# A change to a kernel

A Trainium2 kernel in raw Bass. Each change is traced through the code before it is run; then its result is given, and at the end why.

## The inputs

From the reference program:

~~~python
kernel_name = 'mk_adaln_ffn_d2_seqx_r8_63d281'
~~~

The reference program's inputs, by name, type and shape:

~~~text
x: float32 [64, 32, 512]
itok_B_3_7: int32 [64]
itok_Bx16_0_63: int32 [64, 16]
itok_B_207_1644: int32 [64]
L0_cond_weight: float32 [8, 512, 512]
L0_ffn_base_W: float32 [512, 512]
L0_ffn_router_W: float32 [8, 512]
L0_ffn_lora_A: float32 [8, 512, 16]
L0_ffn_lora_B: float32 [8, 16, 512]
L1_cond_Wq: float32 [4096, 512]
L1_cond_Wk: float32 [1024, 512]
L1_cond_Wv: float32 [1024, 512]
L1_cond_Wo: float32 [512, 4096]
L1_cond_q_norm_w: float32 [128]
L1_cond_k_norm_w: float32 [128]
L1_cond_k_cache: float32 [64, 32, 8, 128]
L1_cond_v_cache: float32 [64, 32, 8, 128]
L1_ffn_codebook: float32 [8192, 8]
L1_ffn_idx_gate: int32 [1376, 64]
L1_ffn_idx_up: int32 [1376, 64]
L1_ffn_idx_down: int32 [512, 172]
~~~

## The kernel

This version passes the check below. Parts that the changes do not touch are left out, as marked.

~~~python
from contextlib import ExitStack
import concourse.bass as bass
from concourse import mybir
F32 = mybir.dt.float32
F32R = mybir.dt.float32r
I32 = mybir.dt.int32
ALU = mybir.AluOpType
ACT = mybir.ActivationFunctionType
AX = mybir.AxisListType
PE_, DVE_, SP_ = mybir.EngineType.PE, mybir.EngineType.DVE, mybir.EngineType.SP
P = 128
S = 32
TB = P // S
D = 512
KC = D // P
NE, RANK = 8, 16
NHALF = 2
PG = 16
PSZ = 32
L = PG * PSZ
HD = 128
REP = 4
HK2 = 4
HQ2 = REP * HK2
QKV = (HQ2 + 2 * HK2) * P
NP = TB * HK2
BIG = 1e30
SCALE = HD ** -0.5
EPS = 1e-6
MAGIC = 12582912.0
TWO_PI = 6.283185307179586
# ... lines 32 to 34 left out
RSQRT_BITS = 1597463007.0
ROPE_UNITS = 5
ROPE_OPS = 4 * ROPE_UNITS + 13 + 2
CHUNK = 43
RED_OPS = 1 + TB + 1 + 1 + 2 + 3 + 1
TAB_OPS = RED_OPS + 3 + 8
RT_OPS = 13
SN_AT = 12
def adaln_ffn_kernel(nc, x, ids, table, seqlens, w_cond, base_w, router_w, lora_a, lora_b,
                     wq, wk, wv, wo, qnw, knw, k_cache, v_cache, codebook, idx_all,
                     con_a, con_b, out):
    NB = x.shape[0]
    NT = NB * S // P
    NPAGES = k_cache.shape[0]
    NID = w_cond.shape[0]
    NG = idx_all.shape[1]
    CW = codebook.shape[1]
    I = NG * P * CW // (3 * D)
    NI = -(-I // P)
    ILAST = I - (NI - 1) * P
    ROUNDS = NG // CHUNK // 2
    assert NB * S == NT * P and NG % (2 * CHUNK) == 0
    GT = 4
    NGRP = NT // GT
    x_t = x.rearrange("(t b) s d -> t (b s) d", b=TB)
    out_t = out.rearrange("(t b) s d -> t (b s) d", b=TB)
    x1_d = nc.dram_tensor("x1_d", (NT, P, D), F32).ap()
    x1t_d = nc.dram_tensor("x1t_d", (NT + 1, P, D), F32).ap()
    tab_d = nc.dram_tensor("tab_d", (NT + 1, P, 4 * HD), F32).ap()
    qkv_d = nc.dram_tensor("qkv_d", (NT + 1, P, QKV), F32).ap()
    a_d = nc.dram_tensor("a_d", (NT, P, D), F32).ap()
    w_d = nc.dram_tensor("w_d", (P, NG * CW), F32).ap()
    with ExitStack() as ctx:
        def sem(name):
            return ctx.enter_context(nc.semaphore(name))
        bank = [ctx.enter_context(nc.psum_tensor(f"bank{i}", [P, 512], F32)) for i in range(8)]
        base = (nc.sbuf_base + 63) // 64 * 64
        at = [base]
        def sb(name, shape, dt=F32):
            t = nc.alloc_sbuf_tensor_at(name, shape, dt, offset=at[0])
            n = 4
            for s in shape[1:]:
                n *= s
            at[0] += (n + 31) // 32 * 32
            return t
# ... lines 80 to 86 left out
        nat_at = at[0] - 4 * 2048
        phase_at = at[0]
# ... lines 89 to 120 left out
        wgt = sb("wgt", [P, NE])
        end0 = at[0]
        at[0] = phase_at
        wqs = sb("wqs", [P, 2, KC, HQ2 * HD], F32R)
        wkvs = sb("wkvs", [P, 2, KC, 2 * HK2 * HD], F32R)
        xt = [sb(f"xt{i}", [P, KC, P]) for i in range(2)]
        xs2 = [sb(f"xs2_{i}", [P, 2, KC, P], F32R) for i in range(2)]
        tab = [sb(f"tab{i}", [P, 4, HD]) for i in range(2)]
        qn = sb("qn", [P, ROPE_UNITS, REP, HD])
        qb = sb("qb", [P, REP, HD])
        qkf = [sb(f"qkf{i}", [P, ROPE_UNITS, REP, HD]) for i in range(2)]
        proj = [sb(f"proj{i}", [P, QKV]) for i in range(2)]
        ssq = [sb(f"ssq{i}", [P, 20]) for i in range(2)]
        xs = sb("xs", [P, 20])
        xh = sb("xh", [P, 20])
        yy = sb("yy", [P, 20])
        y2 = sb("y2", [P, 20])
        y3 = sb("y3", [P, 20])
        yi = sb("yi", [P, 20], I32)
        end1 = at[0]
        at[0] = nat_at
        ots = sb("ots", [P, 2, HQ2, P], F32R)
        wots = sb("wots", [P, 2, HQ2, D], F32R)
        ktall = sb("ktall", [P, NPAGES, HK2, PSZ])
# ... lines 145 to 148 left out
        pz = sb("pz", [P, TB, HK2, P])
        pnt = sb("pnt", [P, HK2, P])
        sn = [sb(f"sn{i}", [P, NP, S]) for i in range(2)]
        qkv = [sb(f"qkv{i}", [P, QKV]) for i in range(2)]
        on = sb("on", [P, HK2, HD])
        an = sb("an", [P, D])
        mask = sb("mask", [P, L])
# ... lines 156 to 160 left out
        rinv = sb("rinv", [P, NP])
        end1 = max(end1, at[0])
        at[0] = phase_at
        wgt_t = [sb(f"w{n}t", [P, KC, I]) for n in "gu"]
        wdt = sb("wdt", [P, NI, D])
        an4 = sb("an4", [P, GT, D])
        at4 = sb("at4", [P, KC, GT * P])
        ht = sb("ht", [P, NI, GT * P])
        sg = [sb(f"sg{i}", [P, GT * P]) for i in range(2)]
        x1b = [sb(f"x1b{i}", [P, D]) for i in range(2)]
        ob = [sb(f"ob{i}", [P, D]) for i in range(2)]
        assert max(end0, end1, at[0]) <= 229344, (end0, end1, at[0])
        c_ld = sem("c_ld")
        c2_ld = sem("c2_ld")
        nat_full = [sem(f"nat_full{j}") for j in range(4)]
        prep_tr = [sem(f"prep_tr{j}") for j in range(4)]
        prep_ev = [sem(f"prep_ev{j}") for j in range(4)]
        phase = sem("phase")
        gate = {e: sem(f"gate_{e}") for e in ("pool", "act", "dve", "sp", "pe")}
# ... lines 180 to 199 left out
        prep_hi = sem("prep_hi")
        unit_mm, unit_cp, unit_ev = sem("unit_mm"), sem("unit_cp"), sem("unit_ev")
        rope = sem("rope")
        pe_v, v_ev = sem("pe_v"), sem("v_ev")
        pe_tb, tb_ev = sem("pe_tb"), sem("tb_ev")
        proj_st = [sem(f"proj_st{i}") for i in range(2)]
        pad_st = sem("pad_st")
# ... lines 207 to 218 left out
        gi_ld = [sem(f"gi_ld{u}") for u in range(2)]
        gat = [sem(f"gat{u}") for u in range(2)]
        g_st = [sem(f"g_st{u}") for u in range(2)]
        an_ld, pe_at, at_ev = sem("an_ld"), sem("pe_at"), sem("at_ev")
        pe_gu, silu, hm = sem("pe_gu"), sem("silu"), sem("hm")
        pe_dn, out_add = sem("pe_dn"), sem("out_add")
        x1b_ld = [sem(f"x1b_ld{i}") for i in range(2)]
        o_st = [sem(f"o_st{i}") for i in range(2)]
        R_BASE = NID
        R_HALF = NID + 1
        HALF_ROUNDS = 4 + 1 + 1 + 4 + NPAGES // 16
        R_FFN = R_HALF + NHALF * HALF_ROUNDS
        def regs(engine, ap):
            return nc.values_load_multi_w_load_instructions(
                ap, engines=[engine], min_val=0, max_val=63,
                skip_runtime_bounds_check_because="they index a table of 64 pages or fewer")[1]
        def cols(j):
            return bank[j][:].rearrange("p (k c) -> p k c", k=4)
        def cond_dst(i, j):
            return wt_all[:, bass.ds(i, 1), :, j * P:(j + 1) * P].rearrange("p a k c -> p (a k) c"), cols(j)
        def base_dst(j):
            return w_base[:, :, j * P:(j + 1) * P], cols(j)
        def wq_dst(i, j, part):
            return wqs[:, part, :, bass.ds(i * 512 + j * P, P)], cols(j)
        def kv_dst(v, j, part):
            return wkvs[:, part, :, v * 512 + j * P:v * 512 + (j + 1) * P], cols(j)
        def wo_dst(i, j, part):
            return wots[:, part, bass.ds(i * 4 + j, 1), :].rearrange("p a d -> p (a d)"), bank[j][:]
        def qt_of(buf):
            return buf[:, 0:HQ2 * P].rearrange("p (b h r s) -> p b h r s", b=TB, h=HK2, r=REP)
        def kt_of(buf):
            return buf[:, HQ2 * P:(HQ2 + HK2) * P]
        def v_of(buf):
            return buf[:, (HQ2 + HK2) * P:QKV]
        def each_tile(engine, tile):
            tile(0, 0, 0, True, False)
            with engine.Fori(0, NT // 2 - 1) as i:
                tile(i * 2 + 1, i, 1, False, False)
                tile(i * 2 + 2, i + 1, 0, False, False)
            tile(NT - 1, NT // 2 - 1, 1, False, True)
        def each_tile_2(engine, tile):
            tile(0, 0, 0, True, False)
            tile(1, 0, 1, False, False)
            with engine.Fori(1, NT // 2 - 1) as i:
                tile(i * 2, i, 0, False, False)
                tile(i * 2 + 1, i, 1, False, False)
            tile(NT - 2, NT // 2 - 1, 0, False, False)
            tile(NT - 1, NT // 2 - 1, 1, False, True)
        SPLITS = 10
        LOADS = (NT // 2 + 1, NT // 2)
        def kt_dst(i, j):
            return (ktall[:, bass.ds(i * 16 + j * 4, 4)].rearrange("p g h s -> p h g s"),
                    bank[j][:].rearrange("p (h g s) -> p h g s", h=HK2, g=4))
        def ffn_dst(u):
            m, c = divmod(u, NI)
            n = P if c < NI - 1 else ILAST
            if m < 2:
                return wgt_t[m][:, :, c * P:c * P + n], cols(u % 4)[:, :, 0:n]
            return wdt[0:n, c, :], bank[u % 4][0:n, :]
        def xtz_diag(b):
            return xtz[:, :, b * (P + S):b * (P + S) + S]
        block = ctx.enter_context(nc.Block())
        @block.sync
        def _(sp):
            def nat_round(rnd, srcs, whole=False):
                for j, (dst, src) in enumerate(srcs):
                    if not (isinstance(rnd, int) and rnd == 0):
                        sp.wait_ge(prep_tr[3 if whole else j], rnd)
                    sp.dma_start(dst, src).then_inc(nat_full[j], 16)
            sp.dma_start(ident[:], con_a[:, 0:P]).then_inc(c_ld, 16)
            nat_round(0, [(nat[j][:], w_cond[0, j * P:(j + 1) * P, :]) for j in range(4)])
# ... lines 290 to 336 left out
            with sp.Fori(0, NHALF) as h:
                sp.drain().then_inc(phase, 1)
                sp.wait_ge(phase, 8 * h + 4)
                sp.sem_inc(gate["sp"], 1)
# ... lines 341 to 345 left out
                def xt_load(t, par):
                    sp.dma_start(xt[par][:].rearrange("p k c -> p (k c)"),
                                 x1t_d[bass.ds(t, 1)].rearrange("a p d -> (a p) d")).then_inc(xt_ld[par], 16)
                def tab_load(t, par):
                    sp.dma_start(tab[par][:].rearrange("p k c -> p (k c)"),
                                 tab_d[bass.ds(t, 1)].rearrange("a p d -> (a p) d")).then_inc(tab_ld[par], 16)
                def proj_store(t, par):
                    sp.dma_start(qkv_d[bass.ds(t, 1)].rearrange("a p d -> (a p) d"), proj[par][:]).then_inc(proj_st[par], 16)
                for t in range(2):
                    xt_load(t, t)
                    tab_load(t, t)
                def project(t, n, par, first, last):
                    g = h * NT + t
                    if not last:
                        sp.wait_ge(xs_lo, g + 1)
                        sp.sem_inc(gate["sp"], 1)
                        xt_load(t + 2, par)
                        sp.wait_ge(rope, g * ROPE_OPS + 4 * ROPE_UNITS)
                        sp.sem_inc(gate["sp"], 1)
                        tab_load(t + 2, par)
                    if not first:
                        sp.wait_ge(tb_ev, g * ROPE_UNITS + 2)
                        sp.sem_inc(gate["sp"], 1)
                        proj_store(t - 1, 1 - par)
                each_tile_2(sp, project)
                sp.wait_ge(tb_ev, (h + 1) * (NT * ROPE_UNITS) + 2)
                sp.sem_inc(gate["sp"], 1)
                proj_store(NT - 1, 1)
                sp.dma_start(qkv_d[NT], proj[1][:]).then_inc(pad_st, 16)
                for par in range(2):
                    sp.wait_ge(proj_st[par], (h + 1) * (16 * (NT // 2)))
                    sp.sem_inc(gate["sp"], 1)
                sp.wait_ge(pad_st, (h + 1) * 16)
                sp.sem_inc(gate["sp"], 1)
                sp.wait_ge(xt_ld[0], (h + 1) * (16 * LOADS[0]))
                sp.sem_inc(gate["sp"], 1)
                sp.wait_ge(tab_ld[0], (h + 1) * (16 * LOADS[0]))
                sp.sem_inc(gate["sp"], 1)
                sp.drain().then_inc(phase, 1)
                sp.wait_ge(phase, 8 * h + 8)
                sp.sem_inc(gate["sp"], 1)
# ... lines 387 to 393 left out
                def v_load(n, par):
                    pg = regs(SP_, pages[0:1, bass.ds(n * PG, PG)])
                    for j in range(PG):
                        q = j % 4
                        sp.dma_start(vg[par][PSZ * q:PSZ * (q + 1), j // 4, :],
                                     v_cache[bass.ds(pg[j], 1), :, bass.ds(h * HK2, HK2), :]
                                     .rearrange("a s h d -> (a s) (h d)")).then_inc(v_ld[par], 16)
                def qkv_load(t, par):
                    sp.dma_start(qkv[par][:], qkv_d[bass.ds(t, 1)].rearrange("a p d -> (a p) d")).then_inc(qkv_ld[par], 16)
                qkv_load(0, 0)
                qkv_load(1, 1)
                v_load(0, 0)
                v_load(1, 1)
                def sum_load(t):
                    sp.wait_ge(a_st, (h * NT + t + 1) * 16)
                    sp.sem_inc(gate["sp"], 1)
                    sp.dma_start(an[:], a_d[bass.ds(t, 1)].rearrange("a p d -> (a p) d")).then_inc(a_ld, 16)
                def sum_store(t):
                    sp.wait_ge(op_ev, h * NT + t + 1)
                    sp.sem_inc(gate["sp"], 1)
                    sp.dma_start(a_d[bass.ds(t, 1)].rearrange("a p d -> (a p) d"), an[:]).then_inc(a_st, 16)
# ... lines 415 to 421 left out
                            sp.sem_inc(gate["sp"], 1)
# ... lines 423 to 431 left out
                sp.sem_inc(gate["sp"], 1)
            sp.drain().then_inc(phase, 1)
            sp.wait_ge(phase, 8 * NHALF + 4)
            sp.wait_ge(a_st, 16 * (NHALF * NT + 1))
            for u in range(2):
                sp.wait_ge(g_st[u], 16 * ROUNDS)
# ... lines 438 to 440 left out
            for u in range(3 * NI):
                m, c = divmod(u, NI)
                n = P if c < NI - 1 else ILAST
                r, j = R_FFN + u // 4, u % 4
                sp.wait_ge(prep_tr[j], r)
                if m < 2:
                    sp.dma_start(nat[j][0:n, :], wrow[m][c * P:c * P + n, :]).then_inc(nat_full[j], 16)
# ... lines 448 to 450 left out
            def an_load(n):
                sp.dma_start(an4[:], a_d[bass.ds(n * GT, GT)].rearrange("t p d -> p t d")).then_inc(an_ld, 16)
            an_load(0)
            def group(n, last):
                if not last:
                    sp.wait_ge(pe_at, (n + 1) * 4)
                    an_load(n + 1)
                for i in range(GT):
                    sp.wait_ge(out_add, n * GT + i + 1)
                    sp.dma_start(x1b[i % 2][:], x1_d[bass.ds(n * GT + i, 1)].rearrange("a p d -> (a p) d")).then_inc(x1b_ld[i % 2], 16)
                    if i >= 1:
                        sp.wait_ge(out_add, n * GT + i + 2)
                        sp.dma_start(out_t[bass.ds(n * GT + i - 1, 1)].rearrange("a p d -> (a p) d"), ob[(i - 1) % 2][:]).then_inc(o_st[(i - 1) % 2], 16)
                sp.wait_ge(out_add, n * GT + GT + 2)
                sp.dma_start(out_t[bass.ds(n * GT + GT - 1, 1)].rearrange("a p d -> (a p) d"), ob[(GT - 1) % 2][:]).then_inc(o_st[(GT - 1) % 2], 16)
            with sp.Fori(0, NGRP - 1) as n:
                group(n, False)
# ... lines 468 to 472 left out
            def load_numbers(r, u):
                pool.dma_start(gidx[u][:], idx_all[:, bass.ds((r * 2 + u) * CHUNK, CHUNK)]).then_inc(gi_ld[u], 16)
            def store(r, u, more):
                pool.wait_ge(gat[u], (r + 1) * (16 * CHUNK))
                pool.sem_inc(gate["pool"], 1)
                pool.dma_start(w_d[:, bass.ds((r * 2 + u) * (CHUNK * CW), CHUNK * CW)],
                               stage[u][:].rearrange("p n c -> p (n c)")).then_inc(g_st[u], 16)
                if more:
                    load_numbers(r + 1, u)
# ... lines 482 to 505 left out
        def _(act):
            def copy(dst, src):
                return nc.scalar.activation(dst, src, ACT.Copy)
            def prep(rnd, dst):
                for j in (0, 2):
                    act.wait_ge(prep_tr[j], rnd + 1)
                    act.sem_inc(gate["act"], 1)
                    o, i = dst(j)
                    copy(o, i).then_inc(prep_ev[j], 1)
            def prep_high(rnd, dst):
                for j in range(4):
                    act.wait_ge(prep_tr[j], rnd + 1)
                    act.sem_inc(gate["act"], 1)
                    o, i = dst(j)
                    copy(o, i).then_inc(prep_hi, 1)
# ... lines 521 to 533 left out
            def l0(t, cond, nxt, prev):
# ... lines 535 to 537 left out
                if cond:
                    act.wait_ge(pe_cond, t + 1)
                    copy(cn[:], bank[1][:]).then_inc(c_ev, 1)
                if nxt:
                    act.wait_ge(pe_xt, t + 2)
# ... lines 543 to 545 left out
                if prev:
                    act.wait_ge(pe_mt, t)
                    copy(mt[:], bank[5][:, 0:P]).then_inc(mt_ev, 1)
                if cond:
                    act.wait_ge(pe_ct, t + 1)
                    copy(ct[:], bank[2][:]).then_inc(ct_ev, 1)
                if prev:
                    act.wait_ge(pe_x1t, t)
                    if not isinstance(t, int) or t > 1:
                        act.wait_ge(x1t_st, (t - 1) * 16)
                    copy(x1t[:], bank[6][:]).then_inc(x1t_ev, 1)
            l0(0, True, True, False)
            l0(1, True, True, True)
# ... lines 559 to 562 left out
            with act.Fori(0, NHALF) as h:
# ... lines 564 to 571 left out
                def x_high(t, n, par):
                    act.wait_ge(xt_ld[par], (h * LOADS[par] + n + 1) * 16)
                    copy(xs2[par][:, 0], xt[par][:]).then_inc(xs_hi, 1)
                def unit(g, par, u, first):
                    act.wait_ge(unit_mm, g * ROPE_UNITS + u + 1)
                    if not first:
                        act.wait_ge(rope, g * ROPE_OPS + (4 * u + 3 - ROPE_OPS))
                    act.sem_inc(gate["act"], 1)
                    copy(qn[:, u].rearrange("p r d -> p (r d)"), bank[u][:]).then_inc(unit_cp, 1)
                    act.wait_ge(unit_cp, g * ROPE_UNITS + u + 1)
                    for i in range(REP):
                        ins = nc.scalar.activation(bank[u][:, i * HD:(i + 1) * HD], bank[u][:, i * HD:(i + 1) * HD], ACT.Square,
                                                   scale=HD ** -0.5, accum_out=ssq[par][:, 4 * u + i:4 * u + i + 1])
                    ins.then_inc(unit_ev, 1)
                def transposed(g, par, q):
                    act.wait_ge(pe_tb, g * ROPE_UNITS + q + 1)
                    src = bank[6 + (par + q) % 2]
                    if q < 4:
                        copy(qt_of(proj[par])[:, :, q], src[:].rearrange("p (r b s) -> p b r s", r=REP, b=TB)).then_inc(tb_ev, 1)
                    else:
                        copy(kt_of(proj[par]), src[:]).then_inc(tb_ev, 1)
                x_high(0, 0, 0)
                def project(t, n, par, first, last):
                    g = h * NT + t
                    for u in range(ROPE_UNITS):
                        unit(g, par, u, first)
                        if u == 1 and not last:
                            if not first:
                                act.wait_ge(pe_v, g)
                            x_high(t + 1, n + par, 1 - par)
                        if u >= 1 and not first:
                            transposed(g - 1, 1 - par, u - 1)
                    act.wait_ge(pe_v, g + 1)
                    if not (isinstance(t, int) and t < 2):
                        act.wait_ge(proj_st[par], (h * (NT // 2) + n) * 16)
                    act.sem_inc(gate["act"], 1)
                    copy(v_of(proj[par]), bank[5][:]).then_inc(v_ev, 1)
                    if not first:
                        transposed(g - 1, 1 - par, 4)
                each_tile_2(act, project)
# ... lines 612 to 620 left out
                def softmax(g, par, p):
                    b, hh = divmod(p, HK2)
                    act.wait_ge(ttr, g * NP + p + 1)
                    nc.scalar.activation(sm[p % 2][:], sm[p % 2][:], ACT.Exp, bias=mp[:, p:p + 1], scale=-1.0,
                                         accum_out=sumc[:, p:p + 1]).then_inc(ex, 1)
                    nc.scalar.activation(pz[:, b, hh, b * S:(b + 1) * S], sn[par][:, p, :], ACT.Exp, bias=mp[:, p:p + 1], scale=-1.0,
                                         accum_out=sumn[:, p:p + 1]).then_inc(exn, 1)
                def pt_out(g, p):
                    act.wait_ge(pe_t, g * NP + p + 1)
                    copy(pts[p % 2][:].rearrange("p k c -> p (k c)"), bank[2 + p % 2][:]).then_inc(pt_a, 1)
                def ot_high(g, b):
                    act.wait_ge(pe_ot, g * TB + b + 1)
                    copy(ots[:, 0, :, b * S:(b + 1) * S], bank[6][:].rearrange("p (h s) -> p h s", s=S)).then_inc(ot_hi, 1)
                def new_scores(g, par):
                    act.wait_ge(pe_sn, g + 1)
                    copy(sn[par][:].rearrange("p n s -> p (n s)"), bank[7][:]).then_inc(sn_ev, 1)
                new_scores(h * NT, 0)
                act.wait_ge(pz_zero, h + 1)
                act.wait_ge(sn_ev, h * NT + 1)
                softmax(h * NT, 0, 0)
                def attend(t, n, par, first, last):
                    g = h * NT + t
                    for p in range(NP):
# ... lines 644 to 649 left out
                        if p % 4 == 3:
                            act.wait_ge(pe_tn, g * TB + p // 4 + 1)
                            copy(pnt[:].rearrange("p h c -> p (h c)"), bank[6][:]).then_inc(tn_ev, 1)
                        if p % 4 == 2 and p >= 6:
                            ot_high(g, (p - 6) // 4)
# ... lines 655 to 660 left out
            act.drain().then_inc(phase, 1)
            act.wait_ge(phase, 8 * NHALF + 4)
            for u in range(3 * NI):
                if u % 2 == 0:
                    act.wait_ge(prep_tr[u % 4], R_FFN + u // 4 + 1)
                    o, i = ffn_dst(u)
                    copy(o, i).then_inc(prep_ev[u % 4], 1)
            def at_out(n):
                for k in range(KC):
                    act.wait_ge(pe_at, n * KC + k + 1)
                    copy(at4[:, k, :], bank[6 + k % 2][:]).then_inc(at_ev, 1)
            at_out(0)
            def group(n, last):
                for c in range(NI):
                    m = P if c < NI - 1 else ILAST
                    act.wait_ge(pe_gu, n * NI + c + 1)
                    if c >= 2:
                        act.wait_ge(hm, n * NI + c - 1)
                    nc.scalar.activation(sg[c % 2][0:m, :], bank[c % 2][0:m, :], ACT.Silu).then_inc(silu, 1)
                if not last:
                    at_out(n + 1)
            with act.Fori(0, NGRP - 1) as n:
                group(n, False)
            group(NGRP - 1, True)
        @block.tensor
        def _(pe):
            def prep(rnd, cols=4):
                for j in range(4):
                    pe.wait_ge(nat_full[j], (rnd + 1) * 16)
                    if not (isinstance(rnd, int) and rnd == 0):
                        pe.wait_ge(prep_ev[j], rnd)
                    for k in range(4):
                        ins = nc.tensor.transpose(bank[j][:, k * P:(k + 1) * P], nat[j][:, k * P:(k + 1) * P], ident[:])
                    ins.then_inc(prep_tr[j], 1)
            def prep_wo(rnd):
                for j in range(4):
                    pe.wait_ge(nat_full[j], (rnd + 1) * 16)
                    pe.wait_ge(prep_ev[j], rnd)
                for j in range(4):
                    for k in range(4):
                        ins = nc.tensor.transpose(bank[j][:, k * P:(k + 1) * P], nat[k][:, j * P:(j + 1) * P], ident[:])
                    ins.then_inc(prep_tr[j], 1)
            def product(out_, x2, w2, first, last):
                for n, (a, b) in enumerate(((0, 0), (0, 1), (1, 0))):
                    ins = nc.tensor.matmul(out_, x2[:, a], w2[:, b], start=first and n == 0, stop=last and n == 2)
                return ins
            def block_t(dst, src, done):
                for k in range(4):
                    ins = nc.tensor.transpose(dst[:, k * P:(k + 1) * P], src[:, k * P:(k + 1) * P], ident[:])
                ins.then_inc(done, 1)
# ... lines 711 to 718 left out
            for j in range(4):
                pe.wait_ge(prep_ev[j], R_BASE + 1)
            pe.wait_ge(r_ev, 1)
            pe.wait_ge(x_ld, 16)
# ... lines 723 to 793 left out
                def transposed(g, par, q):
                    if q == 0:
                        pe.wait_ge(rope, (g + 1) * ROPE_OPS)
                    pe.wait_ge(tb_ev, g * ROPE_UNITS + (q + 1))
                    block_t(bank[6 + (par + q) % 2], qkf[par][:, (q + 1) % ROPE_UNITS].rearrange("p r d -> p (r d)"), pe_tb)
                def project(t, n, par, first, last):
                    g = h * NT + t
                    for u in range(ROPE_UNITS + 1):
                        unit(g, par, u, first)
                        if u and not first:
                            transposed(g - 1, 1 - par, u - 1)
# ... lines 805 to 816 left out
                def new_scores(g, n, par, free, pairs):
                    if pairs[0] == 0:
                        pe.wait_ge(qkv_ld[par], (h * LOADS[par] + n + 1) * 16)
                    if pairs[0] == 0 and free:
                        pe.wait_ge(sn_ev, g)
                    for p in pairs:
                        b, hh = divmod(p, HK2)
                        ins = nc.tensor.matmul(bank[7][:, p * S:(p + 1) * S], qt_of(qkv[par])[:, b, hh].rearrange("p r s -> p (r s)"),
                                               kt_of(qkv[par])[:, hh * P + b * S:hh * P + (b + 1) * S], start=True, stop=True)
                    if pairs[-1] == NP - 1:
                        ins.then_inc(pe_sn, 1)
                def scores(t, par, p, free=True):
                    b, hh = divmod(p, HK2)
                    if hh == 0:
                        pe.wait_ge(kg_rdy, (h * NB + t * TB + b + 1))
                    if free:
                        pe.wait_ge(ttr, (h * NT + t) * NP + (p - 1))
                    nc.tensor.matmul(bank[p % 2][:], qt_of(qkv[par])[:, b, hh].rearrange("p r s -> p (r s)"),
                                     kg[b % 2][:, hh].rearrange("p g s -> p (g s)"), start=True, stop=True).then_inc(s_mm, 1)
                def values(t, p):
                    g = h * NT + t
                    b, hh = divmod(p, HK2)
                    pe.wait_ge(pt_a, g * NP + p + 1)
                    if hh == 0:
                        pe.wait_ge(v_ld[b % 2], (h * (NB // 2) + t * 2 + b // 2 + 1) * (16 * PG))
                        pe.wait_ge(on_rdy, g * TB + b + 1)
                    for c in range(KC):
                        nc.tensor.matmul(bank[4 + b % 2][:, hh * HD:(hh + 1) * HD], pts[p % 2][:, c, :],
                                         vg[b % 2][:, c, hh * HD:(hh + 1) * HD], start=(hh == 0 and c == 0), stop=False,
                                         skip_group_check=True)
                def values_new(t, par, b):
                    g = h * NT + t
                    pe.wait_ge(tn_ev, g * TB + b + 1)
                    for hh in range(HK2):
                        ins = nc.tensor.matmul(bank[4 + b % 2][:, hh * HD:(hh + 1) * HD], pnt[:, hh, :],
                                               v_of(qkv[par])[:, hh * HD:(hh + 1) * HD], start=False, stop=(hh == HK2 - 1),
                                               skip_group_check=True)
                    ins.then_inc(pe_o, 1)
                def out_t_(t, b):
                    pe.wait_ge(on_rdy, (h * NT + t) * TB + b + 3)
                    block_t(bank[6], on[:].rearrange("p h d -> p (h d)"), pe_ot)
                def out_product(g, part):
                    if part == 0:
                        pe.wait_ge(ot_ev, (g + 1) * TB)
                    for k in range(part * HQ2 // 3, (part + 1) * HQ2 // 3):
                        ins = product(bank[7][:], ots[:, :, k, :], wots[:, :, k, :], k == 0, k == HQ2 - 1)
                    if part == 2:
                        ins.then_inc(pe_op, 1)
# ... lines 865 to 908 left out
            pe.drain().then_inc(phase, 1)
            pe.wait_ge(phase, 8 * NHALF + 4)
            for u in range(3 * NI):
                m, c = divmod(u, NI)
                n = P if c < NI - 1 else ILAST
                r, j = R_FFN + u // 4, u % 4
                pe.wait_ge(nat_full[j], (r + 1) * 16)
                pe.wait_ge(prep_ev[j], r)
                for k in range(4):
                    if m < 2:
                        ins = nc.tensor.transpose(bank[j][:, k * P:k * P + n], nat[j][0:n, k * P:(k + 1) * P], ident[0:n, 0:n])
                    else:
                        ins = nc.tensor.transpose(bank[j][0:n, k * P:(k + 1) * P], nat[j][:, k * P:k * P + n], ident[:])
                ins.then_inc(prep_tr[j], 1)
            def at_in(n):
                pe.wait_ge(an_ld, (n + 1) * 16)
                for k in range(KC):
                    if k >= 2:
                        pe.wait_ge(at_ev, n * KC + k - 1)
                    for i in range(GT):
                        ins = nc.tensor.transpose(bank[6 + k % 2][:, i * P:(i + 1) * P], an4[:, i, k * P:(k + 1) * P], ident[:])
                    ins.then_inc(pe_at, 1)
            at_in(0)
            for j in range(4):
                pe.wait_ge(prep_ev[j], R_FFN + (3 * NI - j + 3) // 4)
            def group(n, last):
                pe.wait_ge(at_ev, n * KC + KC)
                for c in range(NI):
                    m = P if c < NI - 1 else ILAST
                    if c >= 2:
                        pe.wait_ge(hm, n * NI + c - 1)
                    for w in range(2):
                        for k in range(KC):
                            ins = nc.tensor.matmul(bank[2 * w + c % 2][0:m, :], wgt_t[w][:, k, c * P:c * P + m], at4[:, k, :],
                                                   start=(k == 0), stop=(k == KC - 1))
                    ins.then_inc(pe_gu, 1)
                if not last:
                    at_in(n + 1)
                pe.wait_ge(hm, n * NI + NI)
                for i in range(GT):
                    pe.wait_ge(out_add, n * GT + i + 1)
                    for c in range(NI):
                        m = P if c < NI - 1 else ILAST
                        ins = nc.tensor.matmul(bank[4 + i % 2][:], ht[0:m, c, i * P:(i + 1) * P], wdt[0:m, c, :],
                                               start=(c == 0), stop=(c == NI - 1))
                    ins.then_inc(pe_dn, 1)
            with pe.Fori(0, NGRP - 1) as n:
                group(n, False)
            group(NGRP - 1, True)
        @block.vector
        def _(dve):
            V = nc.vector
            def prep(rnd, dst):
                for j in (1, 3):
                    dve.wait_ge(prep_tr[j], rnd + 1)
                    dve.sem_inc(gate["dve"], 1)
                    o, i = dst(j)
                    V.tensor_copy(o, i).then_inc(prep_ev[j], 1)
            def prep_low(rnd, n, dst):
                for j in range(4):
                    dve.wait_ge(prep_hi, n * 4 + (j + 1))
                    dve.sem_inc(gate["dve"], 1)
                    (low, src), high = dst(j, 1), dst(j, 0)[0]
                    V.tensor_tensor(low, src, high.bitcast(F32), ALU.subtract).then_inc(prep_ev[j], 1)
            class Steps:
                def __init__(self, sem_, start):
                    self.sem, self.start, self.n = sem_, start, 0
                def done(self, ins):
                    ins.then_inc(self.sem, 1)
                    self.n += 1
                def wait(self):
                    dve.wait_ge(self.sem, self.start + self.n)
# ... lines 981 to 1071 left out
            with dve.Fori(0, NHALF) as h:
# ... lines 1073 to 1113 left out
                def norm(g, par, part):
                    st = Steps(rope, g * ROPE_OPS + 4 * ROPE_UNITS + 13 + part)
                    if part == 0:
                        st.wait()
                    u0, u1 = (0, 2) if part == 0 else (2, ROPE_UNITS)
                    v = qkf[par][:, u0:u1].rearrange("p u r d -> p (u r) d")
                    st.done(V.tensor_tensor(v, v, yy[:, 4 * u0:4 * u1].unsqueeze(2).to_broadcast([P, 4 * (u1 - u0), HD]), ALU.mult))
                def x_low(g, par):
                    dve.wait_ge(xs_hi, g + 1)
                    V.tensor_tensor(xs2[par][:, 1], xt[par][:], xs2[par][:, 0].bitcast(F32), ALU.subtract).then_inc(xs_lo, 1)
                x_low(h * NT, 0)
                def project(t, n, par, first, last):
                    g = h * NT + t
                    for u in range(ROPE_UNITS):
                        rotate(g, n, par, u)
                        if u == 1 and not last:
                            x_low(g + 1, 1 - par)
                    rsqrt(g, par)
                    norm(g, par, 0)
                    norm(g, par, 1)
# ... lines 1134 to 1145 left out
                def gather(n, par, part):
                    pg = regs(DVE_, pages[0:1, bass.ds(n * PG + part * 8, 8)])
                    for i in range(8):
                        ins = V.tensor_copy(kg[par][:, :, part * 8 + i, :],
                                            ktall[:, bass.ds(pg[i], 1)].rearrange("p a h s -> p (a h) s"))
                    if part:
                        ins.then_inc(kg_rdy, 1)
                def key_mask(t, b, free):
                    g = h * NT + t
                    if free:
                        dve.wait_ge(ttr, g * NP + b * HK2)
                        dve.sem_inc(gate["dve"], 1)
                    V.tensor_scalar(mask[:], keyidx[:], seqf[:, bass.ds(t * TB + b, 1)], BIG, ALU.is_ge, ALU.mult).then_inc(mk, 1)
                def least(t, p, free=True):
                    g = h * NT + t
                    b = p // HK2
                    if p % HK2 == 0:
                        key_mask(t, b, free)
                        dve.wait_ge(mk, g * TB + b + 1)
                        dve.sem_inc(gate["dve"], 1)
                    dve.wait_ge(s_mm, g * NP + p + 1)
                    dve.sem_inc(gate["dve"], 1)
                    V.tensor_tensor_reduce(out=sm[p % 2][:], in0=bank[p % 2][:], in1=mask[:], scale=1.0, scalar=mnew[:, p:p + 1],
                                           op0=ALU.add, op1=ALU.min, accum_out=mp[:, p:p + 1]).then_inc(ttr, 1)
                def out_norm(g, b):
                    c = slice(b * HK2, (b + 1) * HK2)
                    dve.wait_ge(pe_o, g * TB + b + 1)
                    V.tensor_tensor(rsum[:, c], sumc[:, c], sumn[:, c], ALU.add).then_inc(osum, 1)
                    dve.wait_ge(osum, (g * TB + b) * 2 + 1)
                    V.reciprocal(rinv[:, c], rsum[:, c]).then_inc(osum, 1)
                    dve.wait_ge(osum, (g * TB + b) * 2 + 2)
                    V.tensor_tensor(on[:], bank[4 + b % 2][:].rearrange("p (h d) -> p h d", h=HK2),
                                    rinv[:, c].unsqueeze(2).to_broadcast([P, HK2, HD]), ALU.mult).then_inc(on_rdy, 1)
                def ot_low(g, b):
                    dve.wait_ge(ot_hi, g * TB + b + 1)
                    V.tensor_tensor(ots[:, 1, :, b * S:(b + 1) * S], bank[6][:].rearrange("p (h s) -> p h s", s=S),
                                    ots[:, 0, :, b * S:(b + 1) * S].bitcast(F32), ALU.subtract).then_inc(ot_ev, 1)
                def new_least(g, par, free):
                    if free:
                        dve.wait_ge(ttr, g * NP)
                    dve.wait_ge(sn_ev, g + 1)
                    V.tensor_reduce(mnew[:], sn[par][:], AX.X, ALU.min).then_inc(mn, 1)
                def sum_add(g):
                    dve.wait_ge(pe_op, g + 1)
                    dve.wait_ge(a_ld, (g + 1) * 16)
                    V.tensor_tensor(an[:], bank[7][:], an[:], ALU.add).then_inc(op_ev, 1)
# ... lines 1192 to 1228 left out
            dve.drain().then_inc(phase, 1)
            dve.wait_ge(phase, 8 * NHALF + 4)
            for u in range(3 * NI):
                if u % 2:
                    dve.wait_ge(prep_tr[u % 4], R_FFN + u // 4 + 1)
                    o, i = ffn_dst(u)
                    V.tensor_copy(o, i).then_inc(prep_ev[u % 4], 1)
            def group(n):
                for c in range(NI):
                    m = P if c < NI - 1 else ILAST
                    dve.wait_ge(silu, n * NI + c + 1)
                    V.tensor_tensor(ht[0:m, c, :], bank[2 + c % 2][0:m, :], sg[c % 2][0:m, :], ALU.mult).then_inc(hm, 1)
                for i in range(GT):
                    dve.wait_ge(pe_dn, n * GT + i + 1)
                    dve.wait_ge(x1b_ld[i % 2], (n * 2 + i // 2 + 1) * 16)
                    if not isinstance(n, int) or i >= 2:
                        dve.wait_ge(o_st[i % 2], (n * 2 + i // 2) * 16)
                    V.tensor_tensor(ob[i % 2][:], bank[4 + i % 2][:], x1b[i % 2][:], ALU.add).then_inc(out_add, 1)
            group(0)
            with dve.Fori(1, NGRP) as n:
                group(n)
_NAMES = ["x", "itok_B_3_7", "itok_Bx16_0_63", "itok_B_207_1644", "L0_cond_weight", "L0_ffn_base_W", "L0_ffn_router_W",
          "L0_ffn_lora_A", "L0_ffn_lora_B", "L1_cond_Wq", "L1_cond_Wk", "L1_cond_Wv", "L1_cond_Wo", "L1_cond_q_norm_w",
          "L1_cond_k_norm_w", "L1_cond_k_cache", "L1_cond_v_cache", "L1_ffn_codebook"]
def kernel(**inputs):
# ... lines 1254 to 1260 left out
    arrays["con_a"] = np.concatenate([np.eye(P), np.tile(np.arange(L), (P, 1))], 1).astype(np.float32)
    invf = (np.float32(1.0) / np.float32(10000.0) ** (np.arange(0, HD, 2, dtype=np.float32) / np.float32(HD))).astype(np.float32)
    tri = (np.arange(NE)[:, None] > np.arange(NE)[None, :]).astype(np.float32).reshape(-1)
    arrays["con_b"] = np.concatenate([np.tile(invf, (P, 1)), (np.arange(P) % S)[:, None], np.tile(tri, (P, 1))], 1).astype(np.float32)
    args = [nc.dram_tensor(n, a.shape, mybir.dt.from_np(a.dtype), kind="ExternalInput").ap() for n, a in arrays.items()]
    out = nc.dram_tensor("out", (64, S, D), F32, kind="ExternalOutput").ap()
# ... lines 1267 to 1270 left out
~~~

## The check

Each version is built for the chip and then run in the instruction-level simulator with its race detector on. The run must end, and the outputs must be finite and agree with the reference within bounds. A version can fail by a data race, a semaphore race, a deadlock, NaN or inf, wrong values, a read of memory that it has not written, or a refusal by the build. The simulator fills memory that was never written with NaN and refuses most reads of bytes that still belong to an earlier tile.

## Change 1, to the kernel above

~~~diff
--- before.py
+++ after.py
@@ -121,6 +121,8 @@
         wgt = sb("wgt", [P, NE])
         end0 = at[0]
         at[0] = phase_at
+        qkv = [sb(f"qkv{i}", [P, QKV]) for i in range(2)]
+        heads_at = at[0]
         wqs = sb("wqs", [P, 2, KC, HQ2 * HD], F32R)
         wkvs = sb("wkvs", [P, 2, KC, 2 * HK2 * HD], F32R)
         xt = [sb(f"xt{i}", [P, KC, P]) for i in range(2)]
@@ -129,7 +131,6 @@
         qn = sb("qn", [P, ROPE_UNITS, REP, HD])
         qb = sb("qb", [P, REP, HD])
         qkf = [sb(f"qkf{i}", [P, ROPE_UNITS, REP, HD]) for i in range(2)]
-        proj = [sb(f"proj{i}", [P, QKV]) for i in range(2)]
         ssq = [sb(f"ssq{i}", [P, 20]) for i in range(2)]
         xs = sb("xs", [P, 20])
         xh = sb("xh", [P, 20])
@@ -138,7 +139,7 @@
         y3 = sb("y3", [P, 20])
         yi = sb("yi", [P, 20], I32)
         end1 = at[0]
-        at[0] = nat_at
+        at[0] = heads_at
         ots = sb("ots", [P, 2, HQ2, P], F32R)
         wots = sb("wots", [P, 2, HQ2, D], F32R)
         ktall = sb("ktall", [P, NPAGES, HK2, PSZ])
@@ -149,7 +150,6 @@
         pz = sb("pz", [P, TB, HK2, P])
         pnt = sb("pnt", [P, HK2, P])
         sn = [sb(f"sn{i}", [P, NP, S]) for i in range(2)]
-        qkv = [sb(f"qkv{i}", [P, QKV]) for i in range(2)]
         on = sb("on", [P, HK2, HD])
         an = sb("an", [P, D])
         mask = sb("mask", [P, L])
@@ -161,15 +161,18 @@
         rinv = sb("rinv", [P, NP])
         end1 = max(end1, at[0])
         at[0] = phase_at
-        wgt_t = [sb(f"w{n}t", [P, KC, I]) for n in "gu"]
-        wdt = sb("wdt", [P, NI, D])
+        wgus = [sb(f"w{n}s", [P, 2, KC, I], F32R) for n in "gu"]
+        wds = sb("wds", [P, 2, NI, D], F32R)
         an4 = sb("an4", [P, GT, D])
-        at4 = sb("at4", [P, KC, GT * P])
-        ht = sb("ht", [P, NI, GT * P])
+        at4 = sb("at4", [P, 2, KC, GT * P], F32R)
+        ht = sb("ht", [P, 2, NI, GT * P], F32R)
         sg = [sb(f"sg{i}", [P, GT * P]) for i in range(2)]
+        end2 = at[0]
+        at[0] = nat_at
         x1b = [sb(f"x1b{i}", [P, D]) for i in range(2)]
         ob = [sb(f"ob{i}", [P, D]) for i in range(2)]
-        assert max(end0, end1, at[0]) <= 229344, (end0, end1, at[0])
+        assert at[0] == phase_at
+        assert max(end0, end1, end2) <= 229344, (end0, end1, end2)
         c_ld = sem("c_ld")
         c2_ld = sem("c2_ld")
         nat_full = [sem(f"nat_full{j}") for j in range(4)]
@@ -219,8 +222,8 @@
         gi_ld = [sem(f"gi_ld{u}") for u in range(2)]
         gat = [sem(f"gat{u}") for u in range(2)]
         g_st = [sem(f"g_st{u}") for u in range(2)]
-        an_ld, pe_at, at_ev = sem("an_ld"), sem("pe_at"), sem("at_ev")
-        pe_gu, silu, hm = sem("pe_gu"), sem("silu"), sem("hm")
+        an_ld, pe_at, at_hi, at_ev = sem("an_ld"), sem("pe_at"), sem("at_hi"), sem("at_ev")
+        pe_gu, silu, hmul, ht_hi, hm = sem("pe_gu"), sem("silu"), sem("hmul"), sem("ht_hi"), sem("hm")
         pe_dn, out_add = sem("pe_dn"), sem("out_add")
         x1b_ld = [sem(f"x1b_ld{i}") for i in range(2)]
         o_st = [sem(f"o_st{i}") for i in range(2)]
@@ -269,12 +272,12 @@
         def kt_dst(i, j):
             return (ktall[:, bass.ds(i * 16 + j * 4, 4)].rearrange("p g h s -> p h g s"),
                     bank[j][:].rearrange("p (h g s) -> p h g s", h=HK2, g=4))
-        def ffn_dst(u):
+        def ffn_dst(u, part):
             m, c = divmod(u, NI)
             n = P if c < NI - 1 else ILAST
             if m < 2:
-                return wgt_t[m][:, :, c * P:c * P + n], cols(u % 4)[:, :, 0:n]
-            return wdt[0:n, c, :], bank[u % 4][0:n, :]
+                return wgus[m][:, part, :, c * P:c * P + n], cols(u % 4)[:, :, 0:n]
+            return wds[0:n, part, c, :], bank[u % 4][0:n, :]
         def xtz_diag(b):
             return xtz[:, :, b * (P + S):b * (P + S) + S]
         block = ctx.enter_context(nc.Block())
@@ -350,7 +353,7 @@
                     sp.dma_start(tab[par][:].rearrange("p k c -> p (k c)"),
                                  tab_d[bass.ds(t, 1)].rearrange("a p d -> (a p) d")).then_inc(tab_ld[par], 16)
                 def proj_store(t, par):
-                    sp.dma_start(qkv_d[bass.ds(t, 1)].rearrange("a p d -> (a p) d"), proj[par][:]).then_inc(proj_st[par], 16)
+                    sp.dma_start(qkv_d[bass.ds(t, 1)].rearrange("a p d -> (a p) d"), qkv[par][:]).then_inc(proj_st[par], 16)
                 for t in range(2):
                     xt_load(t, t)
                     tab_load(t, t)
@@ -367,16 +370,12 @@
                         sp.wait_ge(tb_ev, g * ROPE_UNITS + 2)
                         sp.sem_inc(gate["sp"], 1)
                         proj_store(t - 1, 1 - par)
+                    if isinstance(t, int) and t == 1:
+                        sp.dma_start(qkv_d[NT], qkv[0][:]).then_inc(pad_st, 16)
                 each_tile_2(sp, project)
                 sp.wait_ge(tb_ev, (h + 1) * (NT * ROPE_UNITS) + 2)
                 sp.sem_inc(gate["sp"], 1)
                 proj_store(NT - 1, 1)
-                sp.dma_start(qkv_d[NT], proj[1][:]).then_inc(pad_st, 16)
-                for par in range(2):
-                    sp.wait_ge(proj_st[par], (h + 1) * (16 * (NT // 2)))
-                    sp.sem_inc(gate["sp"], 1)
-                sp.wait_ge(pad_st, (h + 1) * 16)
-                sp.sem_inc(gate["sp"], 1)
                 sp.wait_ge(xt_ld[0], (h + 1) * (16 * LOADS[0]))
                 sp.sem_inc(gate["sp"], 1)
                 sp.wait_ge(tab_ld[0], (h + 1) * (16 * LOADS[0]))
@@ -400,6 +399,11 @@
                                      .rearrange("a s h d -> (a s) (h d)")).then_inc(v_ld[par], 16)
                 def qkv_load(t, par):
                     sp.dma_start(qkv[par][:], qkv_d[bass.ds(t, 1)].rearrange("a p d -> (a p) d")).then_inc(qkv_ld[par], 16)
+                for par in range(2):
+                    sp.wait_ge(proj_st[par], (h + 1) * (16 * (NT // 2)))
+                    sp.sem_inc(gate["sp"], 1)
+                sp.wait_ge(pad_st, (h + 1) * 16)
+                sp.sem_inc(gate["sp"], 1)
                 qkv_load(0, 0)
                 qkv_load(1, 1)
                 v_load(0, 0)
@@ -451,6 +455,8 @@
             def an_load(n):
                 sp.dma_start(an4[:], a_d[bass.ds(n * GT, GT)].rearrange("t p d -> p t d")).then_inc(an_ld, 16)
             an_load(0)
+            for j in range(4):
+                sp.wait_ge(prep_tr[j], R_FFN + (3 * NI - j + 3) // 4)
             def group(n, last):
                 if not last:
                     sp.wait_ge(pe_at, (n + 1) * 4)
@@ -587,9 +593,9 @@
                     act.wait_ge(pe_tb, g * ROPE_UNITS + q + 1)
                     src = bank[6 + (par + q) % 2]
                     if q < 4:
-                        copy(qt_of(proj[par])[:, :, q], src[:].rearrange("p (r b s) -> p b r s", r=REP, b=TB)).then_inc(tb_ev, 1)
+                        copy(qt_of(qkv[par])[:, :, q], src[:].rearrange("p (r b s) -> p b r s", r=REP, b=TB)).then_inc(tb_ev, 1)
                     else:
-                        copy(kt_of(proj[par]), src[:]).then_inc(tb_ev, 1)
+                        copy(kt_of(qkv[par]), src[:]).then_inc(tb_ev, 1)
                 x_high(0, 0, 0)
                 def project(t, n, par, first, last):
                     g = h * NT + t
@@ -604,8 +610,10 @@
                     act.wait_ge(pe_v, g + 1)
                     if not (isinstance(t, int) and t < 2):
                         act.wait_ge(proj_st[par], (h * (NT // 2) + n) * 16)
+                        if par == 0:
+                            act.wait_ge(pad_st, (h + 1) * 16)
                     act.sem_inc(gate["act"], 1)
-                    copy(v_of(proj[par]), bank[5][:]).then_inc(v_ev, 1)
+                    copy(v_of(qkv[par]), bank[5][:]).then_inc(v_ev, 1)
                     if not first:
                         transposed(g - 1, 1 - par, 4)
                 each_tile_2(act, project)
@@ -661,14 +669,17 @@
             act.drain().then_inc(phase, 1)
             act.wait_ge(phase, 8 * NHALF + 4)
             for u in range(3 * NI):
-                if u % 2 == 0:
-                    act.wait_ge(prep_tr[u % 4], R_FFN + u // 4 + 1)
-                    o, i = ffn_dst(u)
-                    copy(o, i).then_inc(prep_ev[u % 4], 1)
+                act.wait_ge(prep_tr[u % 4], R_FFN + u // 4 + 1)
+                o, i = ffn_dst(u, 0)
+                copy(o, i).then_inc(prep_hi, 1)
             def at_out(n):
                 for k in range(KC):
                     act.wait_ge(pe_at, n * KC + k + 1)
-                    copy(at4[:, k, :], bank[6 + k % 2][:]).then_inc(at_ev, 1)
+                    copy(at4[:, 0, k, :], bank[6 + k % 2][:]).then_inc(at_hi, 1)
+            def ht_high(n, c):
+                m = P if c < NI - 1 else ILAST
+                act.wait_ge(hmul, n * NI + c + 1)
+                copy(ht[0:m, 0, c, :], sg[c % 2][0:m, :]).then_inc(ht_hi, 1)
             at_out(0)
             def group(n, last):
                 for c in range(NI):
@@ -677,6 +688,9 @@
                     if c >= 2:
                         act.wait_ge(hm, n * NI + c - 1)
                     nc.scalar.activation(sg[c % 2][0:m, :], bank[c % 2][0:m, :], ACT.Silu).then_inc(silu, 1)
+                    if c:
+                        ht_high(n, c - 1)
+                ht_high(n, NI - 1)
                 if not last:
                     at_out(n + 1)
             with act.Fori(0, NGRP - 1) as n:
@@ -936,11 +950,11 @@
                 for c in range(NI):
                     m = P if c < NI - 1 else ILAST
                     if c >= 2:
-                        pe.wait_ge(hm, n * NI + c - 1)
+                        pe.wait_ge(hmul, n * NI + c - 1)
                     for w in range(2):
                         for k in range(KC):
-                            ins = nc.tensor.matmul(bank[2 * w + c % 2][0:m, :], wgt_t[w][:, k, c * P:c * P + m], at4[:, k, :],
-                                                   start=(k == 0), stop=(k == KC - 1))
+                            ins = product(bank[2 * w + c % 2][0:m, :], wgus[w][:, :, k, c * P:c * P + m], at4[:, :, k, :],
+                                          k == 0, k == KC - 1)
                     ins.then_inc(pe_gu, 1)
                 if not last:
                     at_in(n + 1)
@@ -949,8 +963,8 @@
                     pe.wait_ge(out_add, n * GT + i + 1)
                     for c in range(NI):
                         m = P if c < NI - 1 else ILAST
-                        ins = nc.tensor.matmul(bank[4 + i % 2][:], ht[0:m, c, i * P:(i + 1) * P], wdt[0:m, c, :],
-                                               start=(c == 0), stop=(c == NI - 1))
+                        ins = product(bank[4 + i % 2][:], ht[0:m, :, c, i * P:(i + 1) * P], wds[0:m, :, c, :],
+                                      c == 0, c == NI - 1)
                     ins.then_inc(pe_dn, 1)
             with pe.Fori(0, NGRP - 1) as n:
                 group(n, False)
@@ -1229,24 +1243,38 @@
             dve.drain().then_inc(phase, 1)
             dve.wait_ge(phase, 8 * NHALF + 4)
             for u in range(3 * NI):
-                if u % 2:
-                    dve.wait_ge(prep_tr[u % 4], R_FFN + u // 4 + 1)
-                    o, i = ffn_dst(u)
-                    V.tensor_copy(o, i).then_inc(prep_ev[u % 4], 1)
-            def group(n):
+                dve.wait_ge(prep_hi, NHALF * SPLITS * 4 + u + 1)
+                (low, src), high = ffn_dst(u, 1), ffn_dst(u, 0)[0]
+                V.tensor_tensor(low, src, high.bitcast(F32), ALU.subtract).then_inc(prep_ev[u % 4], 1)
+            def at_low(n):
+                for k in range(KC):
+                    dve.wait_ge(at_hi, n * KC + k + 1)
+                    V.tensor_tensor(at4[:, 1, k, :], bank[6 + k % 2][:], at4[:, 0, k, :].bitcast(F32), ALU.subtract).then_inc(at_ev, 1)
+            def ht_low(n, c):
+                m = P if c < NI - 1 else ILAST
+                dve.wait_ge(ht_hi, n * NI + c + 1)
+                V.tensor_tensor(ht[0:m, 1, c, :], sg[c % 2][0:m, :], ht[0:m, 0, c, :].bitcast(F32), ALU.subtract).then_inc(hm, 1)
+            at_low(0)
+            def group(n, last):
                 for c in range(NI):
                     m = P if c < NI - 1 else ILAST
                     dve.wait_ge(silu, n * NI + c + 1)
-                    V.tensor_tensor(ht[0:m, c, :], bank[2 + c % 2][0:m, :], sg[c % 2][0:m, :], ALU.mult).then_inc(hm, 1)
+                    V.tensor_tensor(sg[c % 2][0:m, :], bank[2 + c % 2][0:m, :], sg[c % 2][0:m, :], ALU.mult).then_inc(hmul, 1)
+                    if c:
+                        ht_low(n, c - 1)
+                ht_low(n, NI - 1)
+                if not last:
+                    at_low(n + 1)
                 for i in range(GT):
                     dve.wait_ge(pe_dn, n * GT + i + 1)
                     dve.wait_ge(x1b_ld[i % 2], (n * 2 + i // 2 + 1) * 16)
                     if not isinstance(n, int) or i >= 2:
                         dve.wait_ge(o_st[i % 2], (n * 2 + i // 2) * 16)
                     V.tensor_tensor(ob[i % 2][:], bank[4 + i % 2][:], x1b[i % 2][:], ALU.add).then_inc(out_add, 1)
-            group(0)
-            with dve.Fori(1, NGRP) as n:
-                group(n)
+            group(0, False)
+            with dve.Fori(1, NGRP - 1) as n:
+                group(n, False)
+            group(NGRP - 1, True)
 _NAMES = ["x", "itok_B_3_7", "itok_Bx16_0_63", "itok_B_207_1644", "L0_cond_weight", "L0_ffn_base_W", "L0_ffn_router_W",
           "L0_ffn_lora_A", "L0_ffn_lora_B", "L1_cond_Wq", "L1_cond_Wk", "L1_cond_Wv", "L1_cond_Wo", "L1_cond_q_norm_w",
           "L1_cond_k_norm_w", "L1_cond_k_cache", "L1_cond_v_cache", "L1_ffn_codebook"]
~~~

### Trace

1. The diff, hunk by hunk.
 - Layout, phases 1 and 2: `qkv` moves to `phase_at`, `proj` is removed, and the attention buffers start at `heads_at` instead of `nat_at`.
 - Layout, FFN: `wgus`, `wds`, `at4` and `ht` become high/low F32R pairs. `x1b` and `ob` move onto the four `nat` buffers.
 - Semaphores: `at_hi`, `hmul` and `ht_hi` are new.
 - `ffn_dst` gains `part`.
 - SP, phase 1: stores come from `qkv`, the pad store moves to t == 1, and the `proj_st`/`pad_st` waits move behind the barrier.
 - SP, FFN: waits on `prep_tr` before `group`.
 - ACT: transposes and V go to `qkv`, with an added `pad_st` wait; it copies all FFN high parts; `at_out` now counts `at_hi`; `ht_high` is new.
 - PE: gate/up (banks 0-3) and down (banks 4-5) use `product`; gate/up waits on `hmul`.
 - DVE: low parts of the weights, `at_low`, `ht_low`, an in-place product in `sg`, and a loop split into `group(0)`, `Fori(1, NGRP - 1)` and `group(NGRP - 1, True)`.

2. Space. `QKV` = 24*128 = 3072, so each `qkv` takes 12288 B. Phase 1 swaps `proj` for `qkv` and keeps its size. The attention area no longer overlays `nat`, so its end rises by 8192 B. The FFN area roughly doubles. Its total needs I, `nc.sbuf_base` and left-out lines 80 to 86, so it cannot be formed; this stays an open risk. `x1b` and `ob` take 4*512*4 = 8192 B, which equals `4 * 2048`, so `assert at[0] == phase_at` holds.

3. Pad store. With NB = 64, NT = 16. SP at t == 1 waits `tb_ev` >= g*5+2 = 7 for h = 0, the same wait that guards the store of tile 0, then issues both stores from `qkv[0]`. Can ACT overwrite `qkv[0]` while the pad store reads it? The next writer is the V copy at t = 2, behind `proj_st[0]` >= (0+1)*16 and `act.wait_ge(pad_st, (h + 1) * 16)`. The Q and K copies of tile 2 come later on the same engine. Closed by that wait.

4. Moved waits. Does `qkv_load(0, 0)` overwrite bytes that a store is still reading, or read DRAM rows that have not landed? SP first waits `proj_st[par]` >= (h+1)*128 for both and `pad_st` >= (h+1)*16, then loads. No other printed phase 2 buffer lies below `heads_at`, so entering the phase with those stores in flight touches nothing else. Closed by the relocated waits.

5. FFN weights. The high/low rounds per half are 4+1+1+4 = `SPLITS` = 10, so `prep_hi` stands at 2*10*4 = 80 on entry. DVE unit u waits for 80+u+1, which ACT's copy of unit u supplies. `prep_ev[u % 4]` rises once per unit, and PE's reuse of bank j waits `prep_ev[j]` >= r. The ACT read, DVE read and next PE write of a bank are thus in sequence, which meets the Trainium skill's PSUM rule that two engines must not touch one bank and quadrant at once. The DVE subtract has one PSUM input and one SBUF input, which is legal.

6. `nat` aliasing. Can an `x1b` load land on a `nat` buffer that PE still reads? SP waits `prep_tr[j]` >= R_FFN + (3*NI-j+3)//4, exactly the number of units u with u % 4 == j, so every transpose of that buffer is complete. The first `ob` write waits on `x1b_ld`, whose load is issued after those waits. Closed.

7. Activations. PE writes bank 6 for k = 2 after `at_ev` >= n*4+1, now raised by the DVE's `at_low`, which itself follows `at_hi`. `at4` is rewritten for n+1 only after `pe_at`, and those transposes follow the gate/up matmuls in PE order; the skill states that matmuls complete in program order. No conflict.

8. Gate/up at c = 2: PE waits `hmul` >= n*NI+1, so both SiLU and the product of chunk 0 have finished with banks 0 and 2. ACT's `silu` of chunk 2 waits `hm` >= n*NI+1, so `ht_low(0)` has read `sg[0]`. The cycle question: ACT issues silu(0), silu(1), high(0), silu(2), high(1); DVE issues mult(0), mult(1), low(0), mult(2), low(1). Low(0) needs high(0), which needs mult(0); silu(2) needs low(0). Each item depends on earlier ones, so there is no deadlock. At the end of n, PE's `hm` >= n*NI+NI covers reuse of both `sg` and banks by n+1.

9. `product` slices: `wgus[w][:, :, k, ...]` is [P, 2, m], `at4[:, :, k, :]` is [P, 2, 512], and `x2[:, a]` selects the part. The first flag is set once, at k == 0 and n == 0. For the down product, rows 0:m match on both operands, and both parts of those rows were written. The output is one bank.

10. DVE output loop. NGRP = 16/4 = 4. The calls are now `group(0, False)`, n = 1 and 2 in the Fori, then `group(3, True)` with a Python integer. The guard reads `if not isinstance(n, int) or i >= 2: dve.wait_ge(o_st[i % 2], (n * 2 + i // 2) * 16)`. For n = 3 and i = 0, `isinstance(n, int)` is true and i < 2, so no wait is emitted; likewise for i = 1. Previously n = 3 ran inside the Fori and had the wait `o_st[0]` >= 6*16 = 96.

11. Does anything else order the write of `ob[0]` for tile 12 after the store of tile 10 from `ob[0]`? SP issues that store in group 2, at i = 3, then the store of tile 11, then in group 3 the load of tile 12. DVE waits `pe_dn` >= 13 and `x1b_ld[0]` >= (6+0+1)*16 = 112. The latter proves that the load of tile 12 landed and that the store of tile 10 was issued earlier, not that it finished reading `ob[0]`. The Trainium skill warns that completion is not FIFO per issuing engine and that only a DMA's own full increment shows it is done. SP's printed group has no `o_st` wait, and PE's waits for the down product are on `out_add` and `hm`. Left-out lines 468 to 472 follow the opening of SP's Fori over groups; any `o_st` wait after its last group would come after this write's load was issued. The read of `ob[0]` and the write by `V.tensor_tensor(ob[i % 2][:], ...)` are unordered. The same holds for `ob[1]`, tile 13 against the store of tile 11.

12. Steps 3 to 9 close. The missing wait of step 10 is present on every schedule, because it is decided when the code is emitted. Timing may keep the values right, since much work lies between, but a race detector looks for an ordering and there is none. The space total of step 2 is the only rival, and it cannot be settled. The forecast is a data race on `ob` in the last FFN group.

Verdict before the run: it fails with a data race (chance of passing: 5 in 100).

### Result

The version passed the check.

## Why change 1 passed

A near version failed with a data race:

~~~text
RaceCondition: Single-core race (core 0)
WRITE(qkv0_94) without proper synchronization with prior op READ(qkv0_94) that updates pad_st to 16, but this WRITE only waited on pad_st >= 0. The prior op is SDMA packets on HWDGE queue of SP (qSPDynamicHW) engines 0,1,2,3,4,5,6,7,8,9,10,11,12,13,14,15 (#151 on engine 0).
Prior Instruction I-414 :  SP DMACopy out=[dt.float32@qkv_d_set+6291456:[[3072, 128], [1, 3072]]] in=[dt.float32@qkv0_94_set:[[3072, 128], [1, 3072]]] queue=qSPDynamicHW mode=Copy oob_is_err=True cce_op=AluOpType.bypass single_packet=False ant_dge_precooked=True  update:S[pad_st]+=16
[cut]
~~~

From that version to this one:

~~~diff
--- before.py
+++ after.py
@@ -611,4 +611,6 @@
                     if not (isinstance(t, int) and t < 2):
                         act.wait_ge(proj_st[par], (h * (NT // 2) + n) * 16)
+                        if par == 0:
+                            act.wait_ge(pad_st, (h + 1) * 16)
                     act.sem_inc(gate["act"], 1)
                     copy(v_of(qkv[par]), bank[5][:]).then_inc(v_ev, 1)
~~~

The pad store is the sharpest edge. At t == 1, SP issues `proj_store(0, 0)` and then `sp.dma_start(qkv_d[NT], qkv[0][:])`. At t = 2, ACT overwrites `qkv[0]` with V. Its wait `proj_st[0]` >= 16 covers the earlier store of tile 0, and nothing about the pad store issued after it. `act.wait_ge(pad_st, (h + 1) * 16)` does cover it. The near version differs only by that wait. Its message names the pad store as the reader, the destination offset 6291456 = 16*128*3072 (row NT = 16), and a write that "only waited on pad_st >= 0".

The other edge is `ob` in `group(NGRP - 1, True)`. For n = 3 and i = 0 or 1 the `o_st` wait disappears. The DVE still waits `x1b_ld[i % 2]` >= 112. SP issued the loads of tiles 12 and 13 after the stores of tiles 10 and 11, on the same queue. All are 128-partition transfers, so k = 16 by the Trainium skill's DMA page. That page states that when a later descriptor of one engine's queue completes, an earlier one has finished reading, though perhaps not writing. Reading `ob` is all the overwrite must wait for. That the checker accepted it on this ground is likely; no message shows it.

On a chip. No chip run of this version is shown, and a pass in the simulator leaves that open.

The trace in hindsight. Step 11 went wrong. It said the `x1b_ld` wait shows the store of tile 10 "was issued earlier, not that it finished reading `ob[0]`". It took "completion is not FIFO per issuing engine" as the whole rule. That warning concerns a later DMA on fewer engines, and writes that have not landed. The DMA page separately guarantees the earlier read within one engine's queue. The printed code had the rest: SP's order in `group`, [P, D] tiles on both sides giving 16 engines each, and the full count (6+0+1)*16 = 112 from seven loads. Step 10's count is right (the lost wait was 96), but its absence is harmless, so step 11's "unordered" and step 12's claim that there is no ordering are false.

Step 3 reached the right line for the pad store, but did not say why `proj_st` fails: the pad store is issued after the one it counts. The space total of step 2 was rightly left open, and this run's build accepted it.

To carry over. When a change drops a wait on a store before its source is overwritten, check whether another wait covers the full count of a later DMA on the same queue and the same engines; that proves the store's read is finished. A wait on an earlier DMA, as `proj_st` is to the pad store, proves nothing about a later one.
